# A change to a kernel

A Trainium2 kernel in raw Bass. Each change is traced through the code before it is run; then its result is given, and at the end why.

## The inputs

From the reference program:

~~~python
kernel_name = 'mk_adaln_d1_jaxref_r8_e0be88'
~~~

The reference program's inputs, by name, type and shape:

~~~text
L0_attn_x: float32 [2, 2048, 128]
L0_attn_W_in: float32 [128, 512]
L0_attn_conv_w: float32 [256, 1, 4]
L0_attn_conv_b: float32 [256]
L0_attn_W_xp: float32 [256, 40]
L0_attn_W_dt: float32 [8, 256]
L0_attn_dt_bias: float32 [256]
L0_attn_A_log: float32 [256, 16]
L0_attn_D_skip: float32 [256]
L0_attn_W_out: float32 [256, 128]
L0_ffn_Wq: float32 [128, 128]
L0_ffn_routers: float32 [255, 128]
L0_ffn_leaf_keys: float32 [256, 128]
L0_ffn_leaf_values: float32 [256, 128]
L0_ffn_Wout_w: float32 [128, 128]
L0_ffn_Wout_b: float32 [128]
L0_c: float32 [2, 128]
L0_wmod: float32 [128, 768]
~~~

## The kernel

This version passes the check below. Parts that the changes do not touch are left out, as marked.

~~~python
import math
import concourse.bass as bass
from concourse import mybir
from contextlib import ExitStack
def kernel_body(
    nc: bass.Bass,
    x: bass.AP,
    W_in: bass.AP,
    conv_w: bass.AP,
    conv_b: bass.AP,
    W_xp: bass.AP,
    W_dt: bass.AP,
    dt_bias: bass.AP,
    A_log: bass.AP,
    D_skip: bass.AP,
    W_out: bass.AP,
    Wq: bass.AP,
    routers: bass.AP,
    leaf_values: bass.AP,
    Wo: bass.AP,
    Wo_b: bass.AP,
    c: bass.AP,
    wmod: bass.AP,
    out: bass.AP,
):
    f32 = mybir.dt.float32
    bf16 = mybir.dt.bfloat16
    ALU = mybir.AluOpType
    ACT = mybir.ActivationFunctionType
    P = 128
    BATCH, L, DM = x.shape
    DI = W_out.shape[0]
    HALVES = DI // P
    R = W_dt.shape[0]
    N = (W_xp.shape[1] - R) // 2
    TAPS = conv_w.shape[2]
    HALO = TAPS - 1
    T = 512
    TILES = T // P
    CHUNKS = L // T
    GROUPS = BATCH * CHUNKS
    STEPS = N * HALVES
    K = GROUPS * STEPS
    NODES = routers.shape[0]
    LEAVES = leaf_values.shape[0]
    DEPTH = LEAVES.bit_length() - 1
    EPS = 1e-5
    THETA = 2.0 ** -5
    KNEE = -math.log(THETA)
    GATE_MIN = 0.25
    QUARTERS = 4
    NQ = N // QUARTERS
    B_HI, C_ROW, B_MID, B_LO = 0, N, 64, 96
    RB, RY, RD, RH = 3, HALVES, 5, 4
    RM = {"f": 2, "t": 1}
    AHEAD_EXP, AHEAD_FILL, AHEAD_DBU, LAG_SUM = 4, 2, 1, 3
    N_STATS, N_XHAT = 5, 7
    F_SILU, F_ABS, F_SP, F_POLY, F_DELTA, F_DU = 11, (15, 17), (18, 19, 20, 21, 22, 23), (22, 23, 24, 25), 26, (27, 28)
    F_HI, F_R1, F_MID, F_R2, F_LO = 24, 25, 26, 27, 28
    T_GATE, T_ADD, T_STATS, T_RSTD, T_XHAT = (2, 3), 15, 16, 17, 19
    U_TANH, U_SIG, U_LEAF, U_FIN = F_SILU, (13, 14), (15, 16, 17, 18, 19, 20), 31
    JOBS = {
        "f": {("z", 0): (1, (0,)), ("z", 1): (1, (1,)), ("xp", 0): (1, (2, 3, 4, 5)), ("xp", 1): (1, (6, 7, 8, 9)),
              ("dt", 0): (1, (13, 14)), ("dt", 1): (1, (15, 16)), ("xd", 0): (1, (17, 18)), ("tr", 0): (2, (28,))},
        "t": {("node", 0): (-2, (1,)), ("node", 1): (-2, (4,)), ("yt", 0): (-1, (7,)), ("yt", 1): (-1, (10,)),
              ("out", 0): (-1, (12, 13)), ("tr", 0): (-1, (21,)), ("pt", 0): (-2, (23,)), ("pt", 1): (-2, (25,)),
              ("ff", 0): (-2, (27, 28, 29))},
    }
    BY_DVE = {"out", "ff"}
    FIRST, LAST = -2, GROUPS + 1
# ... lines 71 to 80 left out
    with ctx:
        def sb(name, shape, dt=f32):
            return ctx.enter_context(nc.sbuf_tensor(name, shape, dt))
        def sem(name):
            return ctx.enter_context(nc.semaphore(name))
        ident = sb("ident", [P, P])
        sel = sb("sel", [P, N, P], bf16)
# ... lines 88 to 91 left out
        neg_knee_col = sb("neg_knee_col", [P, 1])
        knee_ln = sb("knee_ln", [P, 1])
        w_in = sb("w_in", [P, 2 * DI])
        w_xp = sb("w_xp", [P, HALVES, P])
        w_dt = sb("w_dt", [R, DI])
        dtb = sb("dtb", [P, HALVES])
        w_dtin = sb("w_dtin", [P, HALVES, R])
        w_dtin_t = sb("w_dtin_t", [R, DI])
        w_xdt = sb("w_xdt", [P, HALVES, DI])
        w_out = sb("w_out", [P, HALVES, DM])
        wq = sb("wq", [P, DM])
        rout = sb("rout", [P, 2, DM])
        leafv = sb("leafv", [P, 2, DM])
        wo = sb("wo", [P, DM])
        wo_b = sb("wo_b", [1, DM])
        taps = sb("taps", [P, DI, TAPS])
        w_conv = sb("w_conv", [P, TAPS, DI])
        zeros = sb("zeros", [P, HALO])
        cbias = sb("cbias", [P, HALVES])
        dskip = sb("dskip", [P, HALVES])
        alog = sb("alog", [P, HALVES, N])
        a_neg = sb("a_neg", [P, HALVES, N])
        c_col = sb("c_col", [P, BATCH])
        c_silu = sb("c_silu", [P, BATCH])
        c_wide = sb("c_wide", [P, BATCH, P])
        w_mod = sb("w_mod", [P, 6, DM])
        mod_col = sb("mod_col", [P, 6, BATCH])
        gate_raw = sb("gate_raw", [P, BATCH, 2, DM])
        rout_t = sb("rout_t", [P, 2 * P])
        leafv_t = sb("leafv_t", [P, 2 * P])
        wo_t = sb("wo_t", [P, DM])
        w_node = sb("w_node", [P, 2 * P])
        leaf_out = sb("leaf_out", [P, 2, DM])
        w_out_g = sb("w_out_g", [P, BATCH, HALVES, DM])
        leaf_out_g = sb("leaf_out_g", [P, BATCH, 2, DM])
        wo_b_g = sb("wo_b_g", [1, BATCH, DM])
        diag_d = sb("diag_d", [P, HALVES, P])
        xs = sb("xs", [P, GROUPS * TILES, DM])
        dA = sb("dA", [P, RD, T])
        h = sb("h", [P, RH, T])
        hc = sb("hc", [P, RH, T])
        state = sb("state", [P, STEPS])
        c_rows = sb("c_rows", [P, QUARTERS, NQ, T])
        zu = sb("zu", [P, 2, 2 * HALVES, T])
        delta = sb("delta", [P, 2, HALVES, T])
        du = sb("du", [P, 2, HALVES, T])
        b_parts = sb("b_parts", [P, 2, T], bf16)
        f_bn = sb("f_bn", [P, TILES, 6])
# ... lines 140 to 144 left out
        xd = sb("xd", [P, T])
# ... lines 146 to 150 left out
        yg = sb("yg", [P, HALVES, T])
        ygT = sb("ygT", [P, HALVES, T])
# ... lines 153 to 156 left out
        t_xhat = sb("t_xhat", [P, TILES, DM])
        t_hT = sb("t_hT", [P, T])
        go_r = sb("go_r", [P, TILES, LEAVES])
        go_l = sb("go_l", [P, TILES, LEAVES])
        prob = [sb("prob_even", [P, TILES, LEAVES // 2]), sb("prob_odd", [P, TILES, LEAVES])]
        probT = sb("probT", [P, 2, T])
        gate_sgn = prob[1][:, 0:BATCH, :].rearrange("p b (i d) -> p b i d", i=2)
        gate_abs = prob[1][:, BATCH:2 * BATCH, :].rearrange("p b (i d) -> p b i d", i=2)
        bb = [ctx.enter_context(nc.psum_tensor(f"bb{i}", [P, T], f32)) for i in range(RB)]
        yb = [ctx.enter_context(nc.psum_tensor(f"yb{i}", [P, T], f32)) for i in range(RY)]
        mb = {side: [ctx.enter_context(nc.psum_tensor(f"m{side}{i}", [P, T], f32)) for i in range(RM[side])]
              for side in RM}
        c_dram = nc.dram_tensor("c_dram", [GROUPS, N, T], f32, kind="Internal").ap()
# ... lines 170 to 178 left out
        s_pre_pe = sem("pre_products")
# ... lines 180 to 185 left out
        s_fill = sem("b_filled")
        s_dbu = sem("dbu_done")
        s_dA = sem("dA_done")
        s_scan = sem("scan_done")
        s_save = sem("state_saved")
        s_hc = sem("hc_done")
        s_sum = sem("sum_done")
# ... lines 193 to 216 left out
        s_du = sem("du_ready")
# ... lines 218 to 228 left out
        def job(side, name, part, g):
            n = job_at[side, name, part, g]
            return n, mb[side][n % RM[side]]
        def read_step(side, name, part):
            return JOBS[side][name, part][1][-1] + 1
        def wait_job(eng, side, name, part, g):
            eng.wait_ge(s_job[side], job_at[side, name, part, g] + 1)
        def wait_read(eng, side, name, part, g):
            _, by, count = read_at[side][job_at[side, name, part, g]]
            eng.wait_ge(s_read[side, by], count)
        def wait_bank(eng, side, n):
            if n >= RM[side]:
                _, by, count = read_at[side][n - RM[side]]
                eng.wait_ge(s_read[side, by], count)
        def saves(k):
            g, s = divmod(k, STEPS)
            per_batch = (CHUNKS - 1) * STEPS
            return (g // CHUNKS) * per_batch + (g % CHUNKS) * STEPS + (s if g % CHUNKS < CHUNKS - 1 else 0)
        n_front, n_rest = 12, 9
        @block.sync
        def _(sp):
            count = {s_wfront: 0, s_w: 0}
            def load(dst, src, which=s_w):
                count[which] += 1
                sp.dma_start(dst, src, allow_slow_non_contiguous=True).then_inc(which, 16)
            def load_x(g):
                b, ch = divmod(g, CHUNKS)
                sp.dma_start(xs[:, g * TILES:(g + 1) * TILES, :],
                             x[b, ch * T:(ch + 1) * T, :].rearrange("(i p) d -> p i d", p=P)).then_inc(s_x if g else s_x0, 16)
            load_x(0)
            load(c_col[:, :], c.rearrange("b k -> k b"), s_wfront)
            load(w_mod[:, :, :], wmod.rearrange("k (j d) -> k j d", j=6), s_wfront)
            load(w_in[:, :], W_in, s_wfront)
            load(taps[:, :, :].rearrange("p e k -> p (e k)"),
                 conv_w.rearrange("e o k -> (e o k)").partition_broadcast(P), s_wfront)
            load(cbias[:, :], conv_b.rearrange("(h p) -> p h", p=P), s_wfront)
            sp.wait_ge(s_wz, 1)
            xp_v = W_xp.rearrange("(h p) j -> p h j", p=P)
            for row, first, width in ((B_HI, R, N), (C_ROW, R + N, N), (B_MID, R, N), (B_LO, R, N)):
                load(w_xp[:, :, row:row + width], xp_v[:, :, first:first + width], s_wfront)
            load(w_dt[:, :], W_dt, s_wfront)
            load(dtb[:, :], dt_bias.rearrange("(h p) -> p h", p=P), s_wfront)
            load(w_dtin[:, :, :], xp_v[:, :, 0:R], s_wfront)
            load(alog[:, :, :], A_log.rearrange("(h p) n -> p h n", p=P))
            load(dskip[:, :], D_skip.rearrange("(h p) -> p h", p=P))
            load(w_out[:, :, :], W_out.rearrange("(h p) d -> p h d", p=P))
            load(wq[:, :], Wq)
            load(leafv[:, :, :], leaf_values.rearrange("(h p) d -> p h d", p=P))
            load(wo[:, :], Wo)
            load(wo_b[:, :], Wo_b.rearrange("(a n) -> a n", a=1))
            sp.wait_ge(s_rt, 1)
            load(rout[:, 0, :], routers[0:P, :])
            load(rout[0:NODES - P, 1, :], routers[P:NODES, :])
            assert (count[s_wfront], count[s_w]) == (n_front, n_rest)
            for g in range(1, GROUPS):
                load_x(g)
            for g in range(-1, LAST + 1):
                f, u = g + 1, g - 2
                if f < GROUPS:
                    wait_read(sp, "f", "xd", 0, f)
                    sp.dma_start(c_dram[f, :, :], xd[C_ROW:C_ROW + N, :]).then_inc(s_cst, 16)
                    sp.wait_ge(s_cst, 16 * (f + 1))
                    for q in range(QUARTERS):
                        if g >= 0:
                            sp.wait_ge(s_hc, g * STEPS + (q + 1) * NQ * HALVES)
                        src = c_dram[f, q * NQ:(q + 1) * NQ, :].rearrange("n t -> (n t)")
                        sp.dma_start(c_rows[:, q, :, :].rearrange("p n t -> p (n t)"),
                                     src.partition_broadcast(P)).then_inc(s_cld[q], 16)
                if u >= 0:
                    b, ch = divmod(u, CHUNKS)
                    wait_read(sp, "t", "ff", 0, u)
                    sp.dma_start(out[b, ch * T:(ch + 1) * T, :].rearrange("(i p) d -> p i d", p=P),
                                 xs[:, u * TILES:(u + 1) * TILES, :]).then_inc(s_out, 16)
            sp.wait_ge(s_out, 16 * GROUPS)
        @block.gpsimd
        def _(pool):
            seq = 0
            def chain(ins):
                nonlocal seq
                seq += 1
                ins.then_inc(s_pool, 1)
                pool.wait_ge(s_pool, seq)
            nc.gpsimd.memset(w_xp[:, :, :], 0.0).then_inc(s_wz, 1)
            nc.gpsimd.memset(rout[:, 1, :], 0.0).then_inc(s_rt, 1)
            chain(nc.gpsimd.memset(ident[:, :], 0.0))
            chain(nc.gpsimd.affine_select(out=ident[:, :], in_=ident[:, :], compare_op=ALU.not_equal, fill=1.0,
# ... lines 315 to 319 left out
            chain(nc.gpsimd.memset(ones[:, :], 1.0))
            nc.gpsimd.memset(zeros[:, :], 0.0).then_inc(s_const, 1)
            chain(nc.gpsimd.memset(sel[:, :, :], 0.0))
            for first in (B_HI, B_MID, B_LO):
                chain(nc.gpsimd.affine_select(out=sel[:, :, :], in_=sel[:, :, :], compare_op=ALU.not_equal,
                                              fill=1.0, base=-first, pattern=[[-1, N], [0, P]],
                                              channel_multiplier=1))
            nc.gpsimd.memset(half_col[:, :], 0.5).then_inc(s_const, 1)
            def leaf_products(level, side):
                n = 1 << level
                dst = prob[level % 2][:, :, 0:2 * n].rearrange("p i (n two) -> p i n two", two=2)[:, :, :, side]
                node = (go_l, go_r)[side][:, :, n - 1:2 * n - 1]
                if level == 0:
                    return nc.gpsimd.tensor_copy(dst, node)
                return nc.gpsimd.tensor_tensor(dst, prob[(level + 1) % 2][:, :, 0:n], node, ALU.mult)
            for g in range(-1, LAST + 1):
                f, u = g + 1, g - 2
                front, leaf = f < GROUPS, 0 <= u < GROUPS
                for s in range(STEPS):
                    if 0 <= g < GROUPS:
                        k, n = g * STEPS + s, s // HALVES
                        q = n // NQ
                        if s % (NQ * HALVES) == 0:
                            pool.wait_ge(s_cld[q], 16 * (g + 1))
                        pool.wait_ge(s_scan, k + 1)
                        if k >= RH:
                            pool.wait_ge(s_sum, k - RH + 1)
                        nc.gpsimd.tensor_tensor(hc[:, k % RH, :], h[:, k % RH, :], c_rows[:, q, n % NQ, :],
                                                ALU.mult).then_inc(s_hc, 1)
                    if front and s == F_R1:
                        pool.wait_ge(s_hi, f + 1)
                        nc.gpsimd.tensor_tensor(b_rest[:, :], xd[:, :], b_parts[:, f % 2, :],
                                                ALU.subtract).then_inc(s_r1, 1)
                    if front and s == F_R2:
                        pool.wait_ge(s_r1, f + 1)
                        pool.wait_ge(s_mid, f + 1)
                        nc.gpsimd.tensor_tensor(b_rest[:, :], b_rest[:, :], b_parts[:, f % 2, :],
                                                ALU.subtract).then_inc(s_r2, 1)
                    if front and s in F_DU:
                        half = F_DU.index(s)
                        pool.wait_ge(s_delta, HALVES * f + half + 1)
                        pool.wait_ge(s_silu, f + 1)
                        nc.gpsimd.tensor_tensor(du[:, f % 2, half, :], delta[:, f % 2, half, :],
                                                zu[:, f % 2, HALVES + half, :], ALU.mult).then_inc(s_du, 1)
                    if leaf and s in U_LEAF:
                        at = U_LEAF.index(s)
                        if at == 0:
                            pool.wait_ge(s_sig, u + 1)
                            for level in range(DEPTH - 4):
                                chain(leaf_products(level, 0))
# ... lines 370 to 373 left out
                        elif at == 4:
                            if u:
                                wait_job(pool, "t", "pt", 1, u - 1)
                            leaf_products(DEPTH - 1, 0).then_inc(s_leafL, 1)
                        else:
                            leaf_products(DEPTH - 1, 1).then_inc(s_prob, 1)
        @block.scalar
        def _(act):
            seq = 0
            def chain(ins):
                nonlocal seq
                seq += 1
                ins.then_inc(s_aseq, 1)
                act.wait_ge(s_aseq, seq)
            def rstd(var, out_, done, done_sem):
                act.wait_ge(var, done)
                chain(nc.scalar.activation(out_[0][:, :], out_[1][:, :], ACT.Ln))
                nc.scalar.activation(out_[0][:, :], out_[0][:, :], ACT.Exp, scale=-0.5).then_inc(done_sem, 1)
# ... lines 392 to 418 left out
            for g in range(FIRST, LAST + 1):
# ... lines 420 to 422 left out
                for s in range(STEPS):
                    k = g * STEPS + s
                    ke = k + AHEAD_EXP
                    if 0 <= ke < K:
# ... lines 427 to 430 left out
                        if ke >= RD:
                            act.wait_ge(s_scan, ke - RD + 1)
                        if ke == 0:
                            act.wait_ge(s_aneg, 1)
                        nc.scalar.activation(dA[:, ke % RD, :], delta[:, ge % 2, half, :], ACT.Exp,
                                             scale=a_neg[:, half, n:n + 1]).then_inc(s_dA, 1)
                    if norm and s == N_STATS:
                        rstd(s_fvar, (f_rs, f_ve), m2 + 1, s_frs)
                    if norm and s == read_step("f", "tr", 0):
                        fb2 = m2 // CHUNKS
                        if m2:
                            wait_job(act, "f", "xp", 1, m2 - 1)
                        if m2 % CHUNKS:
                            nc.scalar.activation(f_hT[:, 0:HALO], f_hT[:, T:T + HALO], ACT.Copy).then_inc(s_halo, 1)
                        else:
                            nc.scalar.activation(f_hT[:, 0:HALO], zeros[:, :], ACT.Copy).then_inc(s_halo, 1)
                        wait_job(act, "f", "tr", 0, m2)
                        if m2 == 0:
                            act.wait_ge(s_modc, 1)
                        act.wait_ge(s_halo, m2 + 1)
                        nc.scalar.activation(f_hT[:, HALO:HALO + T], job("f", "tr", 0, m2)[1][:, :], ACT.Identity,
                                             scale=mod_col[:, 1, fb2:fb2 + 1],
                                             bias=mod_col[:, 0, fb2:fb2 + 1]).then_inc(s_read["f", "act"], 1)
                    for half in range(HALVES):
                        if front and s == read_step("f", "xp", half):
                            wait_job(act, "f", "xp", half, f)
                            nc.scalar.activation(zu[:, f % 2, HALVES + half, :], job("f", "xp", half, f)[1][:, :],
                                                 ACT.Identity,
                                                 bias=cbias[:, half:half + 1]).then_inc(s_read["f", "act"], 1)
                        if front and s == read_step("f", "z", half):
                            wait_job(act, "f", "z", half, f)
                            if f >= 2:
                                act.wait_ge(s_gate, HALVES * (f - 2) + half + 1)
                            nc.scalar.activation(zu[:, f % 2, half, :], job("f", "z", half, f)[1][:, :],
                                                 ACT.Copy).then_inc(s_read["f", "act"], 1)
                    if front and s == F_SILU:
                        wait_read(act, "f", "xp", 1, f)
                        nc.scalar.activation(zu[:, f % 2, :, :], zu[:, f % 2, :, :], ACT.Silu).then_inc(s_silu, 1)
                    if leaf and s == U_TANH:
                        wait_read(act, "t", "node", 1, u)
                        nc.scalar.activation(go_r[:, :, :], go_r[:, :, :], ACT.Tanh, scale=0.5).then_inc(s_tanh, 1)
                    if s == F_SILU and (front or leaf):
                        nc.scalar.preload_act_table_set("natural_log_exp_and_others")
# ... lines 474 to 480 left out
                    if front and s == read_step("f", "xd", 0):
                        wait_job(act, "f", "xd", 0, f)
                        if f:
                            act.wait_ge(s_cst, 16 * f)
# ... lines 485 to 487 left out
                    if front and s == F_HI:
                        nc.scalar.activation(b_parts[:, f % 2, :], xd[:, :], ACT.Copy).then_inc(s_hi, 1)
                    if front and s == F_MID:
                        act.wait_ge(s_r1, f + 1)
# ... lines 492 to 497 left out
                    if front and s in F_ABS:
                        half = F_ABS.index(s)
                        wait_job(act, "f", "dt", half, f)
                        bank = job("f", "dt", half, f)[1]
                        if f:
# ... lines 503 to 542 left out
        def _(pe):
            def transpose(dst, src):
                return nc.tensor.transpose(dst, src, ident[:, :])
            pe.wait_ge(s_wfront, 16 * n_front)
            pe.wait_ge(s_const, 1)
            pe.wait_ge(s_csilu, 1)
            for m in range(6):
                last = nc.tensor.matmul(yb[0][:, m * BATCH:(m + 1) * BATCH], w_mod[:, m, :], c_silu[:, :],
                                        start=True, stop=True)
            last.then_inc(s_pre_pe, 1)
            pe.wait_ge(s_cwide, 1)
            for b in range(BATCH):
                for i, m in enumerate((2, 5)):
                    last = nc.tensor.matmul(yb[1][:, (2 * b + i) * DM:(2 * b + i + 1) * DM], c_wide[:, b, :],
                                            w_mod[:, m, :], start=True, stop=True)
            last.then_inc(s_pre_pe, 1)
            for hh in range(HALVES):
                last = nc.tensor.transpose(bb[0][0:R, hh * P:(hh + 1) * P], w_dtin[:, hh, :], ident[:, :])
            last.then_inc(s_wdtt, 1)
            pe.wait_ge(s_wdtc, 1)
            for hh in range(HALVES):
                last = nc.tensor.matmul(bb[1][:, hh * DI:(hh + 1) * DI], w_dtin_t[:, hh * P:(hh + 1) * P],
                                        w_dt[:, :], start=True, stop=True)
            last.then_inc(s_wdtp, 1)
            def weight_transposes():
                pe.wait_ge(s_w, 16 * n_rest)
                pe.wait_ge(s_wdt, 1)
                for i in range(2):
                    transpose(bb[0][:, i * P:(i + 1) * P], rout[:, i, :])
                    transpose(bb[1][:, i * P:(i + 1) * P], leafv[:, i, :])
                transpose(bb[2][:, 0:P], wo[:, :]).then_inc(s_pre_pe, 1)
            def weight_products():
                pe.wait_ge(s_pre_cp, 1)
                nc.tensor.matmul(mb["t"][0][:, 0:2 * P], wq[:, :], rout_t[:, :], start=True, stop=True)
                for i in range(2):
                    last = nc.tensor.matmul(mb["t"][0][:, (2 + i) * DM:(3 + i) * DM],
                                            leafv_t[:, i * P:(i + 1) * P], wo_t[:, :], start=True, stop=True)
                last.then_inc(s_pre_pe, 1)
            def product(g, side, name, part, piece, pieces):
                n, bank = job(side, name, part, g)
                b = g // CHUNKS
                if piece == 0:
                    wait_bank(pe, side, n)
                tiles = range(piece * TILES // pieces, (piece + 1) * TILES // pieces)
                if (side, name) == ("f", "tr"):
                    pe.wait_ge(s_fxh, g + 1)
                    for i in tiles:
                        last = transpose(bank[:, i * P:(i + 1) * P], f_xhat[:, i, :])
                elif name == "xp":
                    if piece == 0:
                        wait_read(pe, "f", "tr", 0, g)
                        if g == 0:
                            pe.wait_ge(s_wconv, 1)
                    last = nc.tensor.matmul(bank[:, :], w_conv[:, piece, part * P:(part + 1) * P],
                                            f_hT[:, piece:piece + T], start=piece == 0, stop=piece == TAPS - 1)
                elif name == "z":
                    wait_read(pe, "f", "tr", 0, g)
                    for i in tiles:
                        last = nc.tensor.matmul(bank[:, i * P:(i + 1) * P],
                                                f_hT[:, HALO + i * P:HALO + (i + 1) * P],
                                                w_in[:, DI + part * P:DI + (part + 1) * P], start=True, stop=True)
                elif name == "xd":
                    if piece == 0:
                        pe.wait_ge(s_silu, g + 1)
                    last = nc.tensor.matmul(bank[:, :], w_xp[:, piece, :], zu[:, g % 2, HALVES + piece, :],
                                            start=piece == 0, stop=piece == HALVES - 1)
                elif name == "dt":
                    if piece == 0:
                        pe.wait_ge(s_silu, g + 1)
                        if g == 0:
                            pe.wait_ge(s_wdt, 1)
# ... lines 614 to 620 left out
                elif name == "out":
                    if piece == 0:
                        wait_read(pe, "t", "yt", 1, g)
                        if g == 0:
                            pe.wait_ge(s_wready, 1)
                    for i in tiles:
                        for hh in range(HALVES):
                            last = nc.tensor.matmul(bank[:, i * P:(i + 1) * P], ygT[:, hh, i * P:(i + 1) * P],
                                                    w_out_g[:, b, hh, :], start=hh == 0, stop=hh == HALVES - 1)
                elif (side, name) == ("t", "tr"):
                    pe.wait_ge(s_txh, g + 1)
                    for i in tiles:
                        last = transpose(bank[:, i * P:(i + 1) * P], t_xhat[:, i, :])
                elif name == "node":
                    wait_read(pe, "t", "tr", 0, g)
                    for i in range(2):
                        tile = 2 * part + i
# ... lines 638 to 640 left out
                elif name == "pt":
                    pe.wait_ge(s_prob, g + 1)
                    pe.wait_ge(s_leafL, g + 1)
                    for i in tiles:
                        last = transpose(bank[:, i * P:(i + 1) * P],
                                         prob[(DEPTH - 1) % 2][:, i, part * P:(part + 1) * P])
                else:
                    if piece == 0:
                        wait_read(pe, "t", "pt", 1, g)
                    for i in tiles:
                        dst = bank[:, i * P:(i + 1) * P]
# ... lines 652 to 655 left out
                if piece == pieces - 1:
                    last.then_inc(s_job[side], 1)
            for g in range(FIRST, LAST + 1):
                for s in range(STEPS):
                    k = g * STEPS + s
                    kf, ks = k + AHEAD_FILL, k - LAG_SUM
                    if 0 <= kf < K:
                        gf, sf = divmod(kf, STEPS)
                        if sf == 0:
                            pe.wait_ge(s_lo, gf + 1)
                        if kf == 0:
                            pe.wait_ge(s_pre_cp, 1)
                        if kf >= RB:
                            pe.wait_ge(s_scan, kf - RB + 1)
                        nc.tensor.matmul(bb[kf % RB][:, :], sel[:, sf // HALVES, :], b_parts[:, gf % 2, :],
                                         start=True, stop=True).then_inc(s_fill, 1)
                    if 0 <= ks < K:
                        gs, ss = divmod(ks, STEPS)
                        n, half = divmod(ss, HALVES)
                        hg = HALVES * gs + half
                        bank = yb[hg % RY]
                        tiles = [slice(i * P, (i + 1) * P) for i in range(TILES)]
                        if n == 0:
                            if hg >= RY:
                                pe.wait_ge(s_gate, hg - RY + 1)
                            for tile in tiles:
                                nc.tensor.matmul(bank[:, tile], zu[:, gs % 2, HALVES + half, tile],
                                                 diag_d[:, half, :], start=tile.start == 0, stop=False,
                                                 skip_group_check=True)
                        pe.wait_ge(s_hc, ks + 1)
                        for tile in tiles:
                            last = nc.tensor.matmul(bank[:, tile], hc[:, ks % RH, tile], ident[:, :],
                                                    start=False, stop=n == N - 1, is_transpose=True,
                                                    skip_group_check=True)
                        last.then_inc(s_sum, 1)
                    for side in JOBS:
                        for (name, part), (off, steps) in JOBS[side].items():
                            if s in steps and 0 <= g + off < GROUPS:
# ... lines 694 to 699 left out
        def _(dve):
            seq = 0
            def chain(ins):
                nonlocal seq
                seq += 1
                ins.then_inc(s_dseq, 1)
                dve.wait_ge(s_dseq, seq)
            v = nc.vector
            def stats(g, bn, mv, ve, ready):
                for i in range(TILES):
                    last = v.bn_stats(bn[:, i, :], xs[:, g * TILES + i, :])
                chain(last)
                for i in range(TILES):
                    last = v.bn_aggr(mv[:, i, :], bn[:, i, :])
                chain(last)
                v.tensor_scalar(ve[:, :], mv[:, :, 1], EPS, None, ALU.add).then_inc(ready, 1)
            def normalise(g, mv, rs, rs_ready, xhat, ready):
                dve.wait_ge(rs_ready, g + 1)
                for i in range(TILES):
                    last = v.tensor_scalar(xhat[:, i, :], xs[:, g * TILES + i, :], mv[:, i, 0:1], rs[:, i:i + 1],
                                           ALU.subtract, ALU.mult)
                last.then_inc(ready, 1)
# ... lines 722 to 740 left out
            def gates():
                dve.wait_ge(s_pre_pe, 2)
                chain(v.tensor_copy(gate_raw[:, :, :, :],
                                    yb[1][:, :].rearrange("p (b i d) -> p b i d", b=BATCH, i=2)))
                v.tensor_scalar(gate_sgn[:, :, :, :], gate_raw[:, :, :, :], 0.0, 2.0, ALU.is_ge, ALU.mult)
                chain(v.scalar_tensor_tensor(gate_abs[:, :, :, :], gate_raw[:, :, :, :], -1.0,
                                             gate_raw[:, :, :, :], ALU.mult, ALU.max))
                chain(v.tensor_scalar(gate_abs[:, :, :, :], gate_abs[:, :, :, :], GATE_MIN, None, ALU.max))
                chain(v.scalar_tensor_tensor(gate_raw[:, :, :, :], gate_sgn[:, :, :, :], -1.0,
                                             gate_abs[:, :, :, :], ALU.add, ALU.mult))
            def scan_weights():
                dve.wait_ge(s_w, 16 * n_rest)
                for hh in range(HALVES):
                    v.tensor_scalar(diag_d[:, hh, :], ident[:, :], dskip[:, hh:hh + 1], None, ALU.mult)
                dve.wait_ge(s_aexp, 1)
                v.tensor_scalar(a_neg[:, :, :], a_neg[:, :, :], -1.0, None, ALU.mult).then_inc(s_aneg, 1)
                dve.wait_ge(s_pre_pe, 3)
                v.tensor_copy(rout_t[:, :], bb[0][:, 0:2 * P])
                v.tensor_copy(wo_t[:, :], bb[2][:, 0:P])
                v.tensor_copy(leafv_t[:, :], bb[1][:, 0:2 * P]).then_inc(s_pre_cp, 1)
            def tail_weights():
                dve.wait_ge(s_pre_pe, 4)
                v.tensor_copy(w_node[:, :], mb["t"][0][:, 0:2 * P])
                chain(v.tensor_copy(leaf_out[:, :, :],
                                    mb["t"][0][:, 2 * DM:4 * DM].rearrange("p (i d) -> p i d", d=DM)))
                for b in range(BATCH):
                    for i in range(2):
                        v.tensor_tensor(w_out_g[:, b, i, :], w_out[:, i, :], gate_raw[:, b, 0, :], ALU.mult)
                        v.tensor_tensor(leaf_out_g[:, b, i, :], leaf_out[:, i, :], gate_raw[:, b, 1, :], ALU.mult)
                    last = v.tensor_tensor(wo_b_g[0:1, b, :], wo_b[0:1, :], gate_raw[0:1, b, 1, :], ALU.mult)
                last.then_inc(s_wready, 1)
            for g in range(FIRST, LAST + 1):
                m2, f, t, u = g + 2, g + 1, g - 1, g - 2
                norm, front, tail, leaf = m2 < GROUPS, 0 <= f < GROUPS, 0 <= t < GROUPS, 0 <= u < GROUPS
                for s in range(STEPS):
# ... lines 776 to 778 left out
                        gates()
                    if g == -1 and s == 20:
                        scan_weights()
                    if g == -1 and s == 29:
                        tail_weights()
                    k = g * STEPS + s
                    kd = k + AHEAD_DBU
                    if 0 <= kd < K:
                        gd, sd = divmod(kd, STEPS)
                        half = sd % HALVES
                        if sd < HALVES:
                            dve.wait_ge(s_du, HALVES * gd + half + 1)
                        dve.wait_ge(s_fill, kd + 1)
                        v.tensor_tensor(bb[kd % RB][:, :], du[:, gd % 2, half, :], bb[kd % RB][:, :],
                                        ALU.mult).then_inc(s_dbu, 1)
                    if 0 <= k < K:
                        dve.wait_ge(s_dA, k + 1)
                        dve.wait_ge(s_dbu, k + 1)
                        if k >= RH:
                            dve.wait_ge(s_hc, k - RH + 1)
                        if g % CHUNKS:
                            dve.wait_ge(s_save, saves(k - STEPS + 1))
                        start = state[:, s:s + 1] if g % CHUNKS else 0.0
                        v.tensor_tensor_scan(h[:, k % RH, :], dA[:, k % RD, :], bb[k % RB][:, :], start,
                                             ALU.mult, ALU.add).then_inc(s_scan, 1)
                        if (k - 1) // STEPS % CHUNKS < CHUNKS - 1 and k:
                            dve.wait_ge(s_scan, k)
                            v.tensor_copy(state[:, (k - 1) % STEPS:(k - 1) % STEPS + 1],
                                          h[:, (k - 1) % RH, T - 1:T]).then_inc(s_save, 1)
                    if norm and s == N_STATS:
                        if m2 == 0:
                            dve.wait_ge(s_x0, 16)
                        else:
                            dve.wait_ge(s_x, 16 * (GROUPS - 1))
                        stats(m2, f_bn, f_mv, f_ve, s_fvar)
                    if norm and s == N_XHAT:
                        if m2:
                            wait_job(dve, "f", "tr", 0, m2 - 1)
                        normalise(m2, f_mv, f_rs, s_frs, f_xhat, s_fxh)
                    if front and s in F_POLY:
# ... lines 819 to 834 left out
                    if front and s == F_DELTA:
                        dve.wait_ge(s_dseq, poly_seq)
                        for half in range(HALVES):
                            v.tensor_tensor(delta[:, f % 2, half, :], delta[:, f % 2, half, :], sp_ln[:, half, :],
                                            ALU.add).then_inc(s_delta, 1)
                    if tail and s in T_GATE:
                        half = T_GATE.index(s)
                        hg = HALVES * t + half
                        dve.wait_ge(s_sum, t * STEPS + STEPS - HALVES + half + 1)
                        if t:
                            wait_job(dve, "t", "yt", half, t - 1)
# ... lines 846 to 864 left out
_INS = ["L0_attn_x", "L0_attn_W_in", "L0_attn_conv_w", "L0_attn_conv_b", "L0_attn_W_xp", "L0_attn_W_dt",
        "L0_attn_dt_bias", "L0_attn_A_log", "L0_attn_D_skip", "L0_attn_W_out", "L0_ffn_Wq", "L0_ffn_routers",
        "L0_ffn_leaf_values", "L0_ffn_Wout_w", "L0_ffn_Wout_b", "L0_c", "L0_wmod"]
_OUTS = [((2, 2048, 128), "float32")]
def kernel(**inputs):
# ... lines 870 to 875 left out
    for name in _INS:
        a = _np.ascontiguousarray(inputs[name])
        arrays[f"in_{name}_dram"] = a
        args.append(nc.dram_tensor(f"in_{name}_dram", a.shape, _mybir.dt.from_np(a.dtype), kind="ExternalInput").ap())
    for i, (shape, dtype) in enumerate(_OUTS):
        dt = _mybir.dt.from_np(_np.dtype(dtype))
        args.append(nc.dram_tensor(f"out_{i}_dram", shape, dt, kind="ExternalOutput").ap())
# ... lines 883 to 887 left out
~~~

## The check

Each version is built for the chip and then run in the instruction-level simulator with its race detector on. The run must end, and the outputs must be finite and agree with the reference within bounds. A version can fail by a data race, a semaphore race, a deadlock, NaN or inf, wrong values, a read of memory that it has not written, or a refusal by the build. The simulator fills memory that was never written with NaN and refuses most reads of bytes that still belong to an earlier tile.

## Change 1, to the kernel above

~~~diff
--- before.py
+++ after.py
@@ -51,17 +51,18 @@
     QUARTERS = 4
     NQ = N // QUARTERS
     B_HI, C_ROW, B_MID, B_LO = 0, N, 64, 96
-    RB, RY, RD, RH = 3, HALVES, 5, 4
+    PAIRS = K // HALVES
+    RB, RY, RD, RP, RW = 3, HALVES, 5, 4, 2
     RM = {"f": 2, "t": 1}
-    AHEAD_EXP, AHEAD_FILL, AHEAD_DBU, LAG_SUM = 4, 2, 1, 3
+    AHEAD_EXP, AHEAD_FILL, AHEAD_DBU, LAG_SUM = 4, 3, 2, 5
     N_STATS, N_XHAT = 5, 7
-    F_SILU, F_ABS, F_SP, F_POLY, F_DELTA, F_DU = 11, (15, 17), (18, 19, 20, 21, 22, 23), (22, 23, 24, 25), 26, (27, 28)
-    F_HI, F_R1, F_MID, F_R2, F_LO = 24, 25, 26, 27, 28
-    T_GATE, T_ADD, T_STATS, T_RSTD, T_XHAT = (2, 3), 15, 16, 17, 19
+    F_SILU, F_ABS, F_SP, F_POLY, F_DELTA, F_DU = 12, (16, 18), (19, 20, 21, 22, 23, 24), (22, 23, 24, 26), 27, (28, 29)
+    F_HI, F_R1, F_MID, F_R2, F_LO = 22, 23, 25, 26, 28
+    T_GATE, T_ADD, T_STATS, T_RSTD, T_XHAT = (4, 5), 15, 16, 17, 19
     U_TANH, U_SIG, U_LEAF, U_FIN = F_SILU, (13, 14), (15, 16, 17, 18, 19, 20), 31
     JOBS = {
-        "f": {("z", 0): (1, (0,)), ("z", 1): (1, (1,)), ("xp", 0): (1, (2, 3, 4, 5)), ("xp", 1): (1, (6, 7, 8, 9)),
-              ("dt", 0): (1, (13, 14)), ("dt", 1): (1, (15, 16)), ("xd", 0): (1, (17, 18)), ("tr", 0): (2, (28,))},
+        "f": {("xp", 0): (1, (1, 2, 3, 4)), ("xp", 1): (1, (5, 6, 7, 8)), ("z", 0): (1, (9,)), ("z", 1): (1, (10,)),
+              ("dt", 0): (1, (14, 15)), ("dt", 1): (1, (16, 17)), ("xd", 0): (1, (18, 19)), ("tr", 0): (2, (28,))},
         "t": {("node", 0): (-2, (1,)), ("node", 1): (-2, (4,)), ("yt", 0): (-1, (7,)), ("yt", 1): (-1, (10,)),
               ("out", 0): (-1, (12, 13)), ("tr", 0): (-1, (21,)), ("pt", 0): (-2, (23,)), ("pt", 1): (-2, (25,)),
               ("ff", 0): (-2, (27, 28, 29))},
@@ -95,16 +96,10 @@
         w_xp = sb("w_xp", [P, HALVES, P])
         w_dt = sb("w_dt", [R, DI])
         dtb = sb("dtb", [P, HALVES])
-        w_dtin = sb("w_dtin", [P, HALVES, R])
-        w_dtin_t = sb("w_dtin_t", [R, DI])
         w_xdt = sb("w_xdt", [P, HALVES, DI])
         w_out = sb("w_out", [P, HALVES, DM])
         wq = sb("wq", [P, DM])
-        rout = sb("rout", [P, 2, DM])
-        leafv = sb("leafv", [P, 2, DM])
-        wo = sb("wo", [P, DM])
         wo_b = sb("wo_b", [1, DM])
-        taps = sb("taps", [P, DI, TAPS])
         w_conv = sb("w_conv", [P, TAPS, DI])
         zeros = sb("zeros", [P, HALO])
         cbias = sb("cbias", [P, HALVES])
@@ -114,9 +109,7 @@
         c_col = sb("c_col", [P, BATCH])
         c_silu = sb("c_silu", [P, BATCH])
         c_wide = sb("c_wide", [P, BATCH, P])
-        w_mod = sb("w_mod", [P, 6, DM])
         mod_col = sb("mod_col", [P, 6, BATCH])
-        gate_raw = sb("gate_raw", [P, BATCH, 2, DM])
         rout_t = sb("rout_t", [P, 2 * P])
         leafv_t = sb("leafv_t", [P, 2 * P])
         wo_t = sb("wo_t", [P, DM])
@@ -128,9 +121,9 @@
         diag_d = sb("diag_d", [P, HALVES, P])
         xs = sb("xs", [P, GROUPS * TILES, DM])
         dA = sb("dA", [P, RD, T])
-        h = sb("h", [P, RH, T])
-        hc = sb("hc", [P, RH, T])
-        state = sb("state", [P, STEPS])
+        dbu = sb("dbu", [P, RW, HALVES, T])
+        h = sb("h", [P, RP, HALVES, T])
+        state = sb("state", [P, N, HALVES])
         c_rows = sb("c_rows", [P, QUARTERS, NQ, T])
         zu = sb("zu", [P, 2, 2 * HALVES, T])
         delta = sb("delta", [P, 2, HALVES, T])
@@ -160,6 +153,14 @@
         go_l = sb("go_l", [P, TILES, LEAVES])
         prob = [sb("prob_even", [P, TILES, LEAVES // 2]), sb("prob_odd", [P, TILES, LEAVES])]
         probT = sb("probT", [P, 2, T])
+        taps = ygT[:, :, :].rearrange("p a (b k) -> p (a b) k", k=TAPS)
+        rout = yg[:, 0, 0:2 * DM].rearrange("p (i d) -> p i d", i=2)
+        leafv = yg[:, 0, 2 * DM:4 * DM].rearrange("p (i d) -> p i d", i=2)
+        wo = yg[:, 1, 0:DM]
+        w_dtin = yg[:, 1, DM:DM + HALVES * R].rearrange("p (h r) -> p h r", h=HALVES)
+        w_dtin_t = t_xhat[0:R, 0:HALVES, :].rearrange("r h e -> r (h e)")
+        w_mod = probT[:, :, :].rearrange("p a t -> p (a t)")[:, 0:6 * DM].rearrange("p (j d) -> p j d", j=6)
+        gate_raw = prob[0][:, :, :].rearrange("p i n -> p (i n)").rearrange("p (b i d) -> p b i d", b=BATCH, i=2)
         gate_sgn = prob[1][:, 0:BATCH, :].rearrange("p b (i d) -> p b i d", i=2)
         gate_abs = prob[1][:, BATCH:2 * BATCH, :].rearrange("p b (i d) -> p b i d", i=2)
         bb = [ctx.enter_context(nc.psum_tensor(f"bb{i}", [P, T], f32)) for i in range(RB)]
@@ -240,10 +241,11 @@
             if n >= RM[side]:
                 _, by, count = read_at[side][n - RM[side]]
                 eng.wait_ge(s_read[side, by], count)
-        def saves(k):
-            g, s = divmod(k, STEPS)
-            per_batch = (CHUNKS - 1) * STEPS
-            return (g // CHUNKS) * per_batch + (g % CHUNKS) * STEPS + (s if g % CHUNKS < CHUNKS - 1 else 0)
+        def saves(pair):
+            g, n = divmod(pair, N)
+            return (g // CHUNKS) * (CHUNKS - 1) * N + (g % CHUNKS) * N + (n if saved(pair) else 0)
+        def saved(pair):
+            return pair // N % CHUNKS < CHUNKS - 1
         n_front, n_rest = 12, 9
         @block.sync
         def _(sp):
@@ -274,7 +276,7 @@
             load(w_out[:, :, :], W_out.rearrange("(h p) d -> p h d", p=P))
             load(wq[:, :], Wq)
             load(leafv[:, :, :], leaf_values.rearrange("(h p) d -> p h d", p=P))
-            load(wo[:, :], Wo)
+            load(wo, Wo)
             load(wo_b[:, :], Wo_b.rearrange("(a n) -> a n", a=1))
             sp.wait_ge(s_rt, 1)
             load(rout[:, 0, :], routers[0:P, :])
@@ -290,7 +292,7 @@
                     sp.wait_ge(s_cst, 16 * (f + 1))
                     for q in range(QUARTERS):
                         if g >= 0:
-                            sp.wait_ge(s_hc, g * STEPS + (q + 1) * NQ * HALVES)
+                            sp.wait_ge(s_hc, g * N + (q + 1) * NQ)
                         src = c_dram[f, q * NQ:(q + 1) * NQ, :].rearrange("n t -> (n t)")
                         sp.dma_start(c_rows[:, q, :, :].rearrange("p n t -> p (n t)"),
                                      src.partition_broadcast(P)).then_inc(s_cld[q], 16)
@@ -336,15 +338,16 @@
                 f, u = g + 1, g - 2
                 front, leaf = f < GROUPS, 0 <= u < GROUPS
                 for s in range(STEPS):
-                    if 0 <= g < GROUPS:
-                        k, n = g * STEPS + s, s // HALVES
-                        q = n // NQ
-                        if s % (NQ * HALVES) == 0:
+                    if 0 <= g < GROUPS and s % HALVES == HALVES - 1:
+                        n = s // HALVES
+                        pair, q = g * N + n, n // NQ
+                        if n % NQ == 0:
                             pool.wait_ge(s_cld[q], 16 * (g + 1))
-                        pool.wait_ge(s_scan, k + 1)
-                        if k >= RH:
-                            pool.wait_ge(s_sum, k - RH + 1)
-                        nc.gpsimd.tensor_tensor(hc[:, k % RH, :], h[:, k % RH, :], c_rows[:, q, n % NQ, :],
+                        pool.wait_ge(s_scan, HALVES * (pair + 1))
+                        if saved(pair):
+                            pool.wait_ge(s_save, saves(pair) + 1)
+                        hp = h[:, pair % RP, :, :]
+                        nc.gpsimd.tensor_tensor(hp, hp, c_rows[:, q, n % NQ, :].unsqueeze(1).broadcast_to([P, HALVES, T]),
                                                 ALU.mult).then_inc(s_hc, 1)
                     if front and s == F_R1:
                         pool.wait_ge(s_hi, f + 1)
@@ -439,7 +442,7 @@
                     if norm and s == read_step("f", "tr", 0):
                         fb2 = m2 // CHUNKS
                         if m2:
-                            wait_job(act, "f", "xp", 1, m2 - 1)
+                            wait_job(act, "f", "z", 1, m2 - 1)
                         if m2 % CHUNKS:
                             nc.scalar.activation(f_hT[:, 0:HALO], f_hT[:, T:T + HALO], ACT.Copy).then_inc(s_halo, 1)
                         else:
@@ -464,7 +467,7 @@
                             nc.scalar.activation(zu[:, f % 2, half, :], job("f", "z", half, f)[1][:, :],
                                                  ACT.Copy).then_inc(s_read["f", "act"], 1)
                     if front and s == F_SILU:
-                        wait_read(act, "f", "xp", 1, f)
+                        wait_read(act, "f", "z", 1, f)
                         nc.scalar.activation(zu[:, f % 2, :, :], zu[:, f % 2, :, :], ACT.Silu).then_inc(s_silu, 1)
                     if leaf and s == U_TANH:
                         wait_read(act, "t", "node", 1, u)
@@ -570,7 +573,7 @@
                 for i in range(2):
                     transpose(bb[0][:, i * P:(i + 1) * P], rout[:, i, :])
                     transpose(bb[1][:, i * P:(i + 1) * P], leafv[:, i, :])
-                transpose(bb[2][:, 0:P], wo[:, :]).then_inc(s_pre_pe, 1)
+                transpose(bb[2][:, 0:P], wo).then_inc(s_pre_pe, 1)
             def weight_products():
                 pe.wait_ge(s_pre_cp, 1)
                 nc.tensor.matmul(mb["t"][0][:, 0:2 * P], wq[:, :], rout_t[:, :], start=True, stop=True)
@@ -659,15 +662,16 @@
                 for s in range(STEPS):
                     k = g * STEPS + s
                     kf, ks = k + AHEAD_FILL, k - LAG_SUM
-                    if 0 <= kf < K:
-                        gf, sf = divmod(kf, STEPS)
-                        if sf == 0:
+                    if 0 <= kf < K and kf % HALVES == 0:
+                        pair = kf // HALVES
+                        gf, n = divmod(pair, N)
+                        if n == 0:
                             pe.wait_ge(s_lo, gf + 1)
-                        if kf == 0:
+                        if pair == 0:
                             pe.wait_ge(s_pre_cp, 1)
-                        if kf >= RB:
-                            pe.wait_ge(s_scan, kf - RB + 1)
-                        nc.tensor.matmul(bb[kf % RB][:, :], sel[:, sf // HALVES, :], b_parts[:, gf % 2, :],
+                        if pair >= RB:
+                            pe.wait_ge(s_dbu, pair - RB + 1)
+                        nc.tensor.matmul(bb[pair % RB][:, :], sel[:, n, :], b_parts[:, gf % 2, :],
                                          start=True, stop=True).then_inc(s_fill, 1)
                     if 0 <= ks < K:
                         gs, ss = divmod(ks, STEPS)
@@ -682,9 +686,9 @@
                                 nc.tensor.matmul(bank[:, tile], zu[:, gs % 2, HALVES + half, tile],
                                                  diag_d[:, half, :], start=tile.start == 0, stop=False,
                                                  skip_group_check=True)
-                        pe.wait_ge(s_hc, ks + 1)
+                        pe.wait_ge(s_hc, ks // HALVES + 1)
                         for tile in tiles:
-                            last = nc.tensor.matmul(bank[:, tile], hc[:, ks % RH, tile], ident[:, :],
+                            last = nc.tensor.matmul(bank[:, tile], h[:, ks // HALVES % RP, half, tile], ident[:, :],
                                                     start=False, stop=n == N - 1, is_transpose=True,
                                                     skip_group_check=True)
                         last.then_inc(s_sum, 1)
@@ -782,29 +786,35 @@
                     if g == -1 and s == 29:
                         tail_weights()
                     k = g * STEPS + s
+                    if 0 <= k < K:
+                        n, half = divmod(s, HALVES)
+                        pair = k // HALVES
+                        dve.wait_ge(s_dA, k + 1)
+                        if half == 0:
+                            dve.wait_ge(s_dbu, pair + 1)
+                            if pair >= RP:
+                                dve.wait_ge(s_sum, HALVES * (pair - RP + 1))
+                            if g % CHUNKS:
+                                dve.wait_ge(s_save, saves(pair - N) + 1)
+                        start = state[:, n, half:half + 1] if g % CHUNKS else 0.0
+                        v.tensor_tensor_scan(h[:, pair % RP, half, :], dA[:, k % RD, :], dbu[:, pair % RW, half, :],
+                                             start, ALU.mult, ALU.add).then_inc(s_scan, 1)
+                        if half == 0 and pair and saved(pair - 1):
+                            dve.wait_ge(s_scan, k)
+                            v.tensor_copy(state[:, (pair - 1) % N, :],
+                                          h[:, (pair - 1) % RP, :, T - 1]).then_inc(s_save, 1)
                     kd = k + AHEAD_DBU
-                    if 0 <= kd < K:
-                        gd, sd = divmod(kd, STEPS)
-                        half = sd % HALVES
-                        if sd < HALVES:
-                            dve.wait_ge(s_du, HALVES * gd + half + 1)
-                        dve.wait_ge(s_fill, kd + 1)
-                        v.tensor_tensor(bb[kd % RB][:, :], du[:, gd % 2, half, :], bb[kd % RB][:, :],
+                    if 0 <= kd < K and kd % HALVES == 0:
+                        pair = kd // HALVES
+                        gd, n = divmod(pair, N)
+                        if n == 0:
+                            dve.wait_ge(s_du, HALVES * (gd + 1))
+                        dve.wait_ge(s_fill, pair + 1)
+                        if pair >= RW:
+                            dve.wait_ge(s_scan, HALVES * (pair - RW + 1))
+                        v.tensor_tensor(dbu[:, pair % RW, :, :], du[:, gd % 2, :, :],
+                                        bb[pair % RB][:, :].unsqueeze(1).broadcast_to([P, HALVES, T]),
                                         ALU.mult).then_inc(s_dbu, 1)
-                    if 0 <= k < K:
-                        dve.wait_ge(s_dA, k + 1)
-                        dve.wait_ge(s_dbu, k + 1)
-                        if k >= RH:
-                            dve.wait_ge(s_hc, k - RH + 1)
-                        if g % CHUNKS:
-                            dve.wait_ge(s_save, saves(k - STEPS + 1))
-                        start = state[:, s:s + 1] if g % CHUNKS else 0.0
-                        v.tensor_tensor_scan(h[:, k % RH, :], dA[:, k % RD, :], bb[k % RB][:, :], start,
-                                             ALU.mult, ALU.add).then_inc(s_scan, 1)
-                        if (k - 1) // STEPS % CHUNKS < CHUNKS - 1 and k:
-                            dve.wait_ge(s_scan, k)
-                            v.tensor_copy(state[:, (k - 1) % STEPS:(k - 1) % STEPS + 1],
-                                          h[:, (k - 1) % RH, T - 1:T]).then_inc(s_save, 1)
                     if norm and s == N_STATS:
                         if m2 == 0:
                             dve.wait_ge(s_x0, 16)
~~~

### Trace

1. Hunks in order.
   - Constants: adds PAIRS, RP = 4, RW = 2; AHEAD_FILL/AHEAD_DBU/LAG_SUM become 3/2/5; F_* and T_GATE steps move; xp now precedes z.
   - Buffers: w_dtin, w_dtin_t, rout, leafv, wo, taps, w_mod and gate_raw become views; `h` becomes [P,4,2,T]; `hc` goes; `dbu` and a [P,N,2] `state` appear.
   - Views are cut from ygT, yg, t_xhat, probT and prob_even.
   - `saves`/`saved` count pairs.
   - Sync: `wo` load, and c_rows waits in pairs.
   - Pool: one in-place product per pair.
   - ACT: f_hT and silu waits name z 1.
   - PE: one fill per pair; sums read `h`.
   - DVE: scan first, then save, then one dbu per pair.

2. Sizes. U_FIN = 31 and four quarters fit STEPS = 32, N = 16, HALVES = 2, GROUPS = 8, K = 256, 128 pairs. taps needs 256*4 = 1024 words and ygT has 2*512. w_mod needs 768 of probT's 1024. gate_raw needs 2*2*128 = 512, and prob_even has 4*128. In yg half 0, rout takes 0:256 and leafv 256:512; in half 1, wo takes 0:128 and w_dtin follows. No two overlap. SBUF gains 8 KiB of dbu and loses over 12 KiB of private buffers per partition (h doubles as hc goes), so space shrinks.

3. Is yg overwritten while rout, leafv, wo or w_dtin is still needed? yg is first written by the gate for t = 0, at g = 1. DVE passed `dve.wait_ge(s_pre_pe, 3)` in scan_weights at g = -1, and that count follows the last weight transpose. The Trainium skill's tensor-engine page says matmuls complete in program order, so the w_dtin transposes are done too. t_xhat over w_dtin_t closes by the same DVE wait.

4. w_mod under probT: its printed readers are the preamble matmuls; probT is filled only after a pt job of u = 0 at g = 2, later on PE. taps under ygT: PE takes `s_wconv` before the first xp, and ygT is filled from the later yt job. The reading of taps itself is in front_weights, which is left out.

5. gate_raw under prob_even: could pool's level 0 product overwrite it before tail_weights has read it? tail_weights ends with `s_wready`. PE waits for that at "out" of group 0 (g = 1, s = 12). The node job of u = 0 comes at g = 2, then tanh, then s_sig, which pool awaits. Ordered through that chain.

6. Fill and dbu, first trips. PE fills pair p at k = 2p-3: pair 0 at g = -1, s = 29, after s_lo (F_LO = 28). DVE makes dbu 0 at s = 30 and scans k = 0 behind `s_dbu >= 1`. Pair 3 reuses bb[0] after `s_dbu >= 1`, so dbu 0 has read it. dbu pair 2 reuses slot 0 after `s_scan >= 2`, meaning scans 0 and 1. Both rings close. The weight copies' use of bb closes with `s_pre_cp` at pair 0.

7. In-place h. Scan of pair 4 waits `s_sum >= 2`: both sums of pair 0, which followed its product by `s_hc`. Does pool destroy column T-1 before the state copy reads it? Pool waits `saves(pair) + 1`; for pair 0 that is 1, the copy at k = 2. For pair 15 it is 16, the copy at k = 32. For pair 48 (group 3) saved is false and no copy is made. Group 4 starts from saves = 48, which equals three groups of 16.

8. State reads: pair 16 waits saves(0)+1 = 1, pair 63 waits saves(47)+1 = 48. Half 1 follows on the same queue. The copy waits `s_scan >= k`, so its source scans and the reads of that state column have completed.

9. Does the save placed one pair late make a cycle with du? Pool at s = 29 does pair 14's product, which needs the save at DVE s = 30, then du half 1. DVE at s = 30 issues scan 30, the save of pair 14, and only then the dbu waiting for `s_du`. The needed save is ahead of that wait. If the old order (dbu first) had stayed, it would have hung; the diff moves the scan block up.

10. Sum backpressure: DVE at k = 2p waits for sum ks = k-7, which PE issues at k-2; that needs the product at pool step k-7, needing the save at DVE k-6. No circle. At s = 28, ACT's dA for the next group needs s_delta, and DVE computes that at F_DELTA = 27. R1, MID, R2, LO sit at 23, 25, 26, 28, each behind its predecessor; pool 23 needs DVE 24, which needs dA from ACT 20.

11. Gates. The last sums of t land at PE g = t+1, s = 3 and 4; T_GATE is 4 and 5. PE restarts yb[0] at s = 5 and yb[1] at s = 6 behind `s_gate`. Bank and order agree.

12. Job order for side f: xp0 1-4, xp1 5-8, z0 9, z1 10, with reads at 5, 9, 10, 11; silu at 12 waits for z 1, the last. z1 reuses xp1's bank, read at 9. The z write into zu waits for the gate of f-2. f_hT is rewritten after job z 1 of m2-1, now its last PE reader. Reads at 16 and 18 match F_ABS, xd's read at 20 precedes F_HI = 22. Whether a line orders that xd write before F_HI on ACT lies among the lines left out, as does most of softplus_parts.

13. c_rows: quarter q for g+1 waits `g*16 + (q+1)*4` products; group 0, q = 3 gives 16. Pool reads at `s_cld >= 16*(g+1)`. b_parts slots: HI for f follows the xd job, which PE issues after the last fill of f-2.

14. Operands. dbu multiplies SBUF du by one PSUM input with a zero step; the Trainium skill's PSUM page allows one PSUM tensor input on VectorE. Pool touches SBUF only, and its in-place product has identical in and out addresses. The scan reads two SBUF tensors, both from partition 0. The state copy is [P,2] to [P,2]. h[:, slot, half, tile] is [P,128] for the transposes. `wo` without a slice is a two-dimensional view.

15. Last trips: pair 127 is in group 7, unsaved, so pool does not wait for a copy that never comes. Sum 255 falls at k = 260, g = 8, s = 4, inside the loop, and the gate follows at s = 4 and 5.

16. Weighing: no printed line leaves a fault. The riskiest access is the in-place product against the state copy; `pool.wait_ge(s_save, saves(pair) + 1)` with the scan block ahead of dbu closes it. The remaining doubt is in the softplus and front weight lines left out, with retimed steps. A pass is forecast.

Verdict before the run: it passes the check (chance of passing: 82 in 100).

### Result

The version passed the check.

## Why change 1 passed

A near version deadlocked:

~~~text
DeadlockException: Deadlock detected!
simulate(): machine quiescent with 7 timeline(s) still parked — deadlock:
  Core 0: DVE waits for PE, PE waits for ACT, ACT waits for DVE.
  Core 0: DVE is stuck at I-4932 (EventSemaphore, just before kernel.py:815): b_filled (Sem116) is 19 and must be >= 20. PE I-2431 (Matmult, kernel.py:674) would add 1, but comes 2 instructions after I-2428, where PE is stuck; 108 more instructions would add to it.
  Core 0: PE is stuck at I-2428 (EventSemaphore, just before kernel.py:599): f_product_read_by_act (Sem125) is 17 and must be >= 18. ACT I-1136 (Activation, kernel.py:467) would add 1, but ACT is stuck at it; 46 more instructions would add to it.
[cut]
~~~

From that version to this one:

~~~diff
--- before.py
+++ after.py
@@ -57,11 +57,11 @@
     AHEAD_EXP, AHEAD_FILL, AHEAD_DBU, LAG_SUM = 4, 3, 2, 5
     N_STATS, N_XHAT = 5, 7
-    F_SILU, F_ABS, F_SP, F_POLY, F_DELTA, F_DU = 11, (15, 17), (18, 19, 20, 21, 22, 23), (22, 23, 24, 25), 26, (27, 28)
-    F_HI, F_R1, F_MID, F_R2, F_LO = 24, 25, 26, 27, 28
+    F_SILU, F_ABS, F_SP, F_POLY, F_DELTA, F_DU = 12, (16, 18), (19, 20, 21, 22, 23, 24), (22, 23, 24, 26), 27, (28, 29)
+    F_HI, F_R1, F_MID, F_R2, F_LO = 22, 23, 25, 26, 28
     T_GATE, T_ADD, T_STATS, T_RSTD, T_XHAT = (4, 5), 15, 16, 17, 19
     U_TANH, U_SIG, U_LEAF, U_FIN = F_SILU, (13, 14), (15, 16, 17, 18, 19, 20), 31
     JOBS = {
-        "f": {("z", 0): (1, (0,)), ("z", 1): (1, (1,)), ("xp", 0): (1, (2, 3, 4, 5)), ("xp", 1): (1, (6, 7, 8, 9)),
-              ("dt", 0): (1, (13, 14)), ("dt", 1): (1, (15, 16)), ("xd", 0): (1, (17, 18)), ("tr", 0): (2, (28,))},
+        "f": {("xp", 0): (1, (1, 2, 3, 4)), ("xp", 1): (1, (5, 6, 7, 8)), ("z", 0): (1, (9,)), ("z", 1): (1, (10,)),
+              ("dt", 0): (1, (14, 15)), ("dt", 1): (1, (16, 17)), ("xd", 0): (1, (18, 19)), ("tr", 0): (2, (28,))},
         "t": {("node", 0): (-2, (1,)), ("node", 1): (-2, (4,)), ("yt", 0): (-1, (7,)), ("yt", 1): (-1, (10,)),
               ("out", 0): (-1, (12, 13)), ("tr", 0): (-1, (21,)), ("pt", 0): (-2, (23,)), ("pt", 1): (-2, (25,)),
@@ -443,5 +443,5 @@
                         fb2 = m2 // CHUNKS
                         if m2:
-                            wait_job(act, "f", "xp", 1, m2 - 1)
+                            wait_job(act, "f", "z", 1, m2 - 1)
                         if m2 % CHUNKS:
                             nc.scalar.activation(f_hT[:, 0:HALO], f_hT[:, T:T + HALO], ACT.Copy).then_inc(s_halo, 1)
@@ -468,5 +468,5 @@
                                                  ACT.Copy).then_inc(s_read["f", "act"], 1)
                     if front and s == F_SILU:
-                        wait_read(act, "f", "xp", 1, f)
+                        wait_read(act, "f", "z", 1, f)
                         nc.scalar.activation(zu[:, f % 2, :, :], zu[:, f % 2, :, :], ACT.Silu).then_inc(s_silu, 1)
                     if leaf and s == U_TANH:
~~~

The riskiest point is ACT's copy of z into `zu`. It waits on `act.wait_ge(s_gate, HALVES * (f - 2) + half + 1)`, so it depends on DVE's gate for group f - 2.

LAG_SUM = 5 puts the last sums at PE s = 3 and 4, and `T_GATE` at (4, 5). The near version still had z at steps 0 and 1, read at 1 and 2. At g = 1, f = 2, ACT at s = 1 wanted the first gate. PE at s = 2 stood before the first xp product, awaiting ACT's read count 18 (likely the two-bank ring). DVE at s = 4 awaited `b_filled` 20: dbu pair 19, whose fill PE issues at s = 3. The gate stands behind that dbu on DVE, which closes the message's ring.

`("z", 0): (1, (9,)), ("z", 1): (1, (10,))` keeps it right: z is read at 10 and 11, after gates at 4 and 5, and xp at 1 to 8 no longer queues behind z.

The kernel before the change also had z first, but its gates were at 2 and 3 and its fills led by 2. The fill for DVE's s = 2 left PE at s = 1, ahead of the blocked product.

The rule comes from the code: each engine's stream stops at an unmet wait.

The trace in hindsight. Steps 6 to 11 decided most of it: the rings for `bb`, `dbu` and `h`, the state copies and the du order recount correctly. Step 9's claim that the old order would hang is sound on the printed lines, but not run.

The gap is in step 12. It says "The z write into zu waits for the gate of f-2" and does not follow that wait through PE and DVE, which is the ring that stopped the near version. Its read steps 10 and 11, beside step 11's gates at 4 and 5, hold the answer unused.

Steps 4, 10, 12 and 16 rest partly on left-out front weight and softplus lines. The result settles those for the simulator, not for a chip.

To carry over. When a change delays a producer such as the gates, recheck every wait on it in the other engines' step schedules. Follow each ring through bank reuse and through what stands ahead of the producer on its own queue.
